# A change to a kernel

A Trainium2 kernel in raw Bass. Each change is traced through the code before it is run; then its result is given, and at the end why.

## The kernel

This version passes the check below. Parts that the changes do not touch are left out, as marked.

~~~python
from contextlib import ExitStack
import concourse.bass as bass
from concourse import mybir
F32 = mybir.dt.float32
BF16 = mybir.dt.bfloat16
I32 = mybir.dt.int32
ALU = mybir.AluOpType
ACT = mybir.ActivationFunctionType
AX = mybir.AxisListType
P = 128
B, T, HID = 4, 512, 512
TOK = B * T
H, D, K = 16, 128, 4
C = H * D
N = B * H
INTER, LUT = 1376, 16
KH = HID // P
OT = (INTER + P - 1) // P
OLAST = INTER - (OT - 1) * P
BLK = 512
NBLK = TOK // BLK
TT = BLK // P
EPS = 1e-5
S2 = 1.0 / D
CH = 16
SUP = 32
CPS = SUP // CH
NCH = T // CH
DH = 64
NP = N * D // DH
KW = 6 * CH
# ... lines 32 to 40 left out
class Steps:
    def __init__(self, sem, per, turn):
        self.sem, self.per, self.turn, self.n = sem, per, turn, 0
    def mark(self, ins):
        ins.then_inc(self.sem, 1)
        self.n += 1
        return self.n
    def wait(self, eng, n):
        eng.wait_ge(self.sem, self.turn * self.per + n)
    def end(self):
        assert self.n == self.per, (self.n, self.per)
class Space:
    def __init__(self, nc, ctx, tag):
        self.nc, self.ctx, self.tag = nc, ctx, tag
    def sb(self, name, shape, dt=F32):
        return self.ctx.enter_context(self.nc.sbuf_tensor(f"{self.tag}_{name}", shape, dt))
# ... lines 57 to 59 left out
    def sem(self, name):
        return self.ctx.enter_context(self.nc.semaphore(f"{self.tag}_{name}"))
    def sems(self, name, n):
        return [self.sem(f"{name}{j}") for j in range(n)]
def identity_step(pool, ident, sem):
    pool.memset(ident[:, :], 0.0).then_inc(sem, 1)
    pool.wait_ge(sem, 1)
    pool.affine_select(out=ident[:, :], in_=ident[:, :], compare_op=ALU.not_equal, fill=1.0, base=0,
                       pattern=[[-1, P]], channel_multiplier=1).then_inc(sem, 1)
def dequantise(nc, wg, wu, wd, lut, gate_idx, up_idx, down_idx, wg_d, wu_d, wd_d):
    with ExitStack() as ctx:
# ... lines 71 to 109 left out
        def _(act):
            for n, (m, src, dst) in enumerate(pieces):
# ... lines 112 to 117 left out
                act.activation(idxb[n % 2][:, 0:w], src, ACT.Copy).then_inc(cast_done, 1)
        @block.vector
        def _(dve):
            dve.wait_ge(lut_in, 16)
            for n, (m, src, dst) in enumerate(pieces):
                w = src.shape[1]
                dve.wait_ge(cast_done, n + 1)
                for k in range(LUT):
# ... lines 126 to 128 left out
                    if k == 0:
                        dve.tensor_scalar(dst, hot[0][:, 0:w], lut_sb[:, 0:1], None, ALU.mult).then_inc(acc_done, 1)
                    else:
                        dve.wait_ge(acc_done, LUT * n + k)
                        dve.scalar_tensor_tensor(dst, hot[k % 2][:, 0:w], lut_sb[:, k:k + 1], dst,
                                                 ALU.mult, ALU.add).then_inc(acc_done, 1)
def ffn(nc, tag, wg, wu, wd, src, dst, load=None):
    with ExitStack() as ctx:
        s_ = Space(nc, ctx, tag)
# ... lines 138 to 140 left out
        xnT = s_.sb("xnT", [P, KH, BLK])
        hT = s_.sb("hT", [P, OT, BLK])
        sil = [s_.sb(f"sil{j}", [P, BLK]) for j in range(2)]
        st = s_.sb("st", [P, TT, 6])
        mv = s_.sb("mv", [P, TT, 2])
        ve = s_.sb("ve", [P, TT])
        half = s_.sb("half", [P, TT])
        rstd = s_.sb("rstd", [P, TT])
        hold = s_.sb("hold", [P, 1])
        ident = s_.sb("ident", [P, P])
        tp = s_.ps("tp", 2)
        pg = s_.ps("pg", 2)
        pu = s_.ps("pu", 2)
        po = s_.ps("po", 2)
        w_in = s_.sem("w_in")
        ident_done = s_.sem("ident_done")
        half_done = s_.sem("half_done")
        x_in = s_.sems("x_in", 2)
        y_out = s_.sems("y_out", 2)
        stats = s_.sem("stats")
        rstd_done = s_.sem("rstd_done")
        xn_done = s_.sem("xn_done")
        tp_done = s_.sem("tp_done")
        tp_free = s_.sem("tp_free")
        gate_done = s_.sem("gate_done")
# ... lines 166 to 169 left out
        y_done = s_.sem("y_done")
        xv = src.rearrange("(b t p) h -> b p t h", t=TT, p=P)
        yv = dst.rearrange("(b t p) h -> b p t h", t=TT, p=P)
# ... lines 173 to 175 left out
        def _(sp):
            if load:
                for w, d in load:
                    sp.dma_start(w[:, :, :], d).then_inc(w_in, 16)
            with sp.Fori(0, NBLK // 2) as i:
                for u in range(2):
                    sp.wait_ge(y_out[u], i * 16)
                    sp.dma_start(x[u][:, :, :], xv[i * 2 + u]).then_inc(x_in[u], 16)
        @block.gpsimd
        def _(pool):
            identity_step(pool, ident, ident_done)
            pool.memset(half[:, :], -0.5).then_inc(half_done, 1)
            pool.wait_ge(half_done, 1)
            with pool.Fori(0, NBLK // 2) as i:
                for u in range(2):
                    pool.wait_ge(stats, (i * 2 + u + 1) * (2 * TT + 1))
                    pool.tensor_tensor(rstd[:, :], ve[:, :], half[:, :], ALU.pow).then_inc(rstd_done, 1)
                    pool.wait_ge(y_done, (i * 2 + u + 1) * TT)
                    pool.dma_start(yv[i * 2 + u], y[u][:, :, :]).then_inc(y_out[u], 16)
            for u in range(2):
                pool.wait_ge(y_out[u], 16 * NBLK // 2)
        @block.tensor
        def _(pe):
            pe.sem_inc(tp_free, BANKS)
            pe.sem_inc(h_done, BANKS)
            pe.wait_ge(ident_done, 2)
            if load:
                pe.wait_ge(w_in, 16 * len(load))
            with pe.Fori(0, NBLK // 2) as i:
                for u in range(2):
                    blk = i * 2 + u
                    pe.wait_ge(xn_done, (blk + 1) * TT)
                    for k in range(KH):
                        pe.wait_ge(tp_free, blk * KH + k + 1)
                        for t in range(TT):
                            last = pe.transpose(tp[k % 2][:, t * P:(t + 1) * P], xn[:, t, k * P:(k + 1) * P], ident[:, :])
                        last.then_inc(tp_done, 1)
                    pe.wait_ge(tp_free, blk * KH + KH + BANKS)
                    for o in range(OT):
# ... lines 215 to 217 left out
                        for k in range(KH):
                            last = pe.matmul(pg[bank][0:m, :], wg[:, k, o * P:o * P + m], xnT[:, k, :],
                                             start=(k == 0), stop=(k == KH - 1))
                        last.then_inc(gate_done, 1)
                        for k in range(KH):
                            last = pe.matmul(pu[bank][0:m, :], wu[:, k, o * P:o * P + m], xnT[:, k, :],
                                             start=(k == 0), stop=(k == KH - 1))
                        last.then_inc(up_done, 1)
                    pe.wait_ge(h_done, blk * OT + OT + BANKS)
                    for t in range(TT):
                        if t >= 2:
                            pe.wait_ge(y_done, blk * TT + t - 1)
                        else:
                            pe.wait_ge(y_done, blk * TT)
                        for o in range(OT):
                            m = P if o < OT - 1 else OLAST
                            last = pe.matmul(po[t % 2][:, :], hT[0:m, o, t * P:(t + 1) * P], wd[0:m, o, :],
                                             start=(o == 0), stop=(o == OT - 1))
                        last.then_inc(o_done, 1)
# ... lines 237 to 251 left out
        def _(dve):
            with dve.Fori(0, NBLK // 2) as i:
                for u in range(2):
# ... lines 255 to 268 left out
                    for t in range(TT):
                        dve.tensor_scalar(xn[:, t, :], x[u][:, t, :], mv[:, t, 0:1], rstd[:, t:t + 1],
                                          ALU.subtract, ALU.mult).then_inc(xn_done, 1)
                    for o in range(OT):
# ... lines 273 to 277 left out
                        dve.tensor_tensor(hT[0:m, o, :], sil[bank][0:m, :], pu[bank][0:m, :], ALU.mult).then_inc(h_done, 1)
                    for t in range(TT):
                        dve.wait_ge(o_done, blk * TT + t + 1)
                        dve.wait_ge(y_out[u], i * 16)
                        dve.scalar_tensor_tensor(y[u][:, t, :], po[t % 2][:, :], 0.5, x[u][:, t, :],
                                                 ALU.mult, ALU.add).then_inc(y_done, 1)
def decays(nc, x1, xnT_d, a_d, beta_d, Wa, ba, Wb, bb):
    with ExitStack() as ctx:
        s_ = Space(nc, ctx, "dc")
        x = [s_.sb(f"x{j}", [P, TT, HID]) for j in range(2)]
        xn = s_.sb("xn", [P, TT, HID])
        xnT = s_.sb("xnT", [P, KH, TOK])
        st = s_.sb("st", [P, TT, 6])
        mv = s_.sb("mv", [P, TT, 2])
        ve = s_.sb("ve", [P, TT])
        half = s_.sb("half", [P, TT])
        rstd = s_.sb("rstd", [P, TT])
        ident = s_.sb("ident", [P, P])
        wa = [s_.sb(f"wa{j}", [P, KH, BLK]) for j in range(2)]
        wb = s_.sb("wb", [P, KH, 2 * H])
        bab = s_.sb("bab", [P, C])
        bbc = s_.sb("bbc", [2 * H, 1])
        RA = 4
        sa = [s_.sb(f"sa{j}", [P, BLK]) for j in range(RA)]
        be = s_.sb("be", [2 * H, B, 2, T])
        tp = s_.ps("tp", 2)
        pa = s_.ps("pa", 4)
        ident_done = s_.sem("ident_done")
        half_done = s_.sem("half_done")
        x_in = s_.sems("x_in", 2)
        w_in = s_.sem("w_in")
        wa_in = s_.sems("wa_in", 2)
        stats = s_.sem("stats")
        rstd_done = s_.sem("rstd_done")
        xn_done = s_.sem("xn_done")
        tp_done = s_.sem("tp_done")
        tp_free = s_.sem("tp_free")
# ... lines 315 to 321 left out
        sig_done = s_.sem("sig_done")
        a_out = s_.sems("a_out", RA)
        xv = x1.rearrange("(b t p) h -> b p t h", t=TT, p=P)
        wav = Wa.rearrange("(k p) c -> p k c", p=P)
        NT = TOK // P
        CB = C // BLK
        block = ctx.enter_context(nc.Block())
        @block.sync
        def _(sp):
            sp.dma_start(x[0][:, :, :], xv[0]).then_inc(x_in[0], 16)
            sp.dma_start(x[1][:, :, :], xv[1]).then_inc(x_in[1], 16)
            sp.dma_start(wb[:, :, :], Wb.rearrange("(k p) c -> p k c", p=P)).then_inc(w_in, 16)
            sp.dma_start(bab[:, :], ba.rearrange("(o c) -> o c", o=1).broadcast_to([P, C])).then_inc(w_in, 16)
            sp.dma_start(bbc[:, :], bb.rearrange("(c o) -> c o", o=1)).then_inc(w_in, 16)
            for u in range(2):
                sp.dma_start(wa[u][:, :, :], wav[:, :, u * BLK:(u + 1) * BLK]).then_inc(wa_in[u], 16)
            for blk in range(2, NBLK):
                sp.wait_ge(xn_done, (blk - 1) * TT)
                sp.dma_start(x[blk % 2][:, :, :], xv[blk]).then_inc(x_in[blk % 2], 16)
            sp.wait_ge(tp_free, NBLK * KH + 2)
            sp.dma_start(xnT_d, xnT[:, :, :]).then_inc(xnT_out, 16)
            sp.wait_ge(nbeta_done, B)
            bv = beta_d.rearrange("(b q) c t -> q b c t", b=B)
            for b in range(B):
                sp.dma_start(bv[:, b, :, 0:T], be[:, b]).then_inc(beta_out, 16)
            for cb in range(CB):
# ... lines 348 to 351 left out
                with sp.Fori(0, NT // RA) as j:
                    for r in range(RA):
                        sp.wait_ge(sig_done, j * RA + (cb * NT + r + 1))
                        sp.dma_start(a_d[r * P:(r + 1) * P, j, cb * BLK:(cb + 1) * BLK], sa[r][:, :])\
                          .then_inc(a_out[r], 16)
            sp.wait_ge(xnT_out, 16)
            sp.wait_ge(beta_out, 16 * B)
            for r in range(RA):
                sp.wait_ge(a_out[r], 16 * CB * NT // RA)
        @block.gpsimd
        def _(pool):
            identity_step(pool, ident, ident_done)
            pool.memset(half[:, :], -0.5).then_inc(half_done, 1)
            pool.wait_ge(half_done, 1)
            for blk in range(NBLK):
                pool.wait_ge(stats, (blk + 1) * (2 * TT + 1))
                pool.tensor_tensor(rstd[:, :], ve[:, :], half[:, :], ALU.pow).then_inc(rstd_done, 1)
        @block.tensor
        def _(pe):
            pe.sem_inc(tp_free, 2)
            pe.sem_inc(sum_done, 4)
            pe.wait_ge(ident_done, 2)
            for blk in range(NBLK):
                pe.wait_ge(xn_done, (blk + 1) * TT)
                for k in range(KH):
                    pe.wait_ge(tp_free, blk * KH + k + 1)
                    for t in range(TT):
                        last = pe.transpose(tp[k % 2][:, t * P:(t + 1) * P], xn[:, t, k * P:(k + 1) * P], ident[:, :])
                    last.then_inc(tp_done, 1)
            pe.wait_ge(tp_free, NBLK * KH + 2)
            pe.wait_ge(w_in, 48)
            for b in range(B):
                if b >= 2:
                    pe.wait_ge(beta_done, b - 1)
                for k in range(KH):
                    last = pe.matmul(tp[b % 2][0:2 * H, :], wb[:, k, :], xnT[:, k, b * T:(b + 1) * T],
                                     start=(k == 0), stop=(k == KH - 1))
                last.then_inc(b_done, 1)
            with pe.Fori(0, CB // 2) as i:
                for u in range(2):
                    pe.wait_ge(wa_in[u], (i + 1) * 16)
                    for t in range(NT):
                        n = (i * 2 + u) * NT + t
                        pe.wait_ge(sum_done, n + 1)
                        for k in range(KH):
                            last = pe.matmul(pa[t % 4][:, :], xnT[:, k, t * P:(t + 1) * P], wa[u][:, k, :],
                                             start=(k == 0), stop=(k == KH - 1))
                        last.then_inc(pa_done, 1)
        @block.scalar
        def _(act):
            for blk in range(NBLK):
                for k in range(KH):
                    act.wait_ge(tp_done, blk * KH + k + 1)
                    act.activation(xnT[:, k, blk * BLK:(blk + 1) * BLK], tp[k % 2][:, :], ACT.Copy).then_inc(tp_free, 1)
            act.wait_ge(w_in, 48)
            for b in range(B):
                act.wait_ge(b_done, b + 1)
                act.activation(be[:, b, 0, :], tp[b % 2][0:2 * H, :], ACT.Sigmoid, bias=bbc[:, 0:1]).then_inc(beta_done, 1)
# ... lines 410 to 417 left out
        def _(dve):
            for blk in range(NBLK):
# ... lines 420 to 423 left out
                steps.wait(dve, n)
                for t in range(TT):
                    m = steps.mark(dve.bn_aggr(mv[:, t, :], st[:, t, :]))
                steps.wait(dve, m)
                steps.mark(dve.tensor_scalar(ve[:, :], mv[:, :, 1], EPS, None, ALU.add))
                steps.end()
                dve.wait_ge(rstd_done, blk + 1)
                if blk:
                    dve.wait_ge(tp_done, blk * KH)
                for t in range(TT):
                    dve.tensor_scalar(xn[:, t, :], x[blk % 2][:, t, :], mv[:, t, 0:1], rstd[:, t:t + 1],
                                      ALU.subtract, ALU.mult).then_inc(xn_done, 1)
            dve.wait_ge(w_in, 48)
            for cb in range(CB):
                with dve.Fori(0, NT // RA) as j:
                    for r in range(RA):
                        dve.wait_ge(pa_done, j * RA + (cb * NT + r + 1))
                        dve.wait_ge(a_out[r], (j + cb * (NT // RA)) * 16)
                        dve.tensor_tensor(sa[r][:, :], pa[r][:, :], bab[:, cb * BLK:(cb + 1) * BLK], ALU.add)\
                           .then_inc(sum_done, 1)
def heads(nc, xnT_d, kq_d, kt_d, v_d, Wqkv, conv):
    with ExitStack() as ctx:
        s_ = Space(nc, ctx, "hd")
        xnT = s_.sb("xnT", [P, KH, TOK])
# ... lines 448 to 450 left out
        ident = s_.sb("ident", [P, P])
        R = 4
        yr = [s_.sb(f"y{j}", [P, T]) for j in range(R)]
        kq = [[s_.sb(f"kq{u}{b}", [P, T, 2]) for b in range(B)] for u in range(2)]
        vr = [s_.sb(f"v{b}", [P, T]) for b in range(B)]
        tr = [s_.sb(f"t{j}", [P, TT, P]) for j in range(B)]
        kp = [s_.sb(f"kp{j}", [P, 3, TT, P], BF16) for j in range(B)]
        kr = [s_.sb(f"kr{j}", [P, TT, P]) for j in range(2)]
        pp = s_.ps("pp", R)
        pt = s_.ps("pt", 2)
        ident_done = s_.sem("ident_done")
        x_in = s_.sem("x_in")
        w_in = s_.sems("w_in", 2)
        cw_in = s_.sem("cw_in")
        cwh_done = s_.sem("cwh_done")
        proj_done = s_.sem("proj_done")
        conv_open = s_.sem("conv_open")
        taps = s_.sem("taps")
        conv_done = s_.sem("conv_done")
# ... lines 470 to 476 left out
        kq_out = [s_.sems(f"kq_out{u}", B) for u in range(2)]
        v_out = s_.sems("v_out", B)
        k_out = s_.sems("k_out", B)
# ... lines 480 to 497 left out
        def _(sp):
            for b in range(B):
                sp.dma_start(xnT[:, :, b * T:(b + 1) * T], xnT_d[:, :, b * T:(b + 1) * T]).then_inc(x_in, 16)
            with sp.Fori(0, H // 2) as i:
                for n in range(NU + LAG_EV):
                    if n < NU and UNITS[n][1] == 2:
                        u, m, b = UNITS[n]
                        sp.wait_ge(silu_done, i * NU + n + 1)
                        sp.dma_start(kq_d[:, b * H + i * 2 + u, 0:T, :], kq[u][b][:, :, :]).then_inc(kq_out[u][b], 16)
                    if n - LAG_K3 in nth and UNITS[n - LAG_K3][1] == 0:
                        u, m, b = UNITS[n - LAG_K3]
                        sp.wait_ge(k3_done, i * NKV + u * B + b + 1)
                        for part in range(3):
                            dst = kt_d[part, 0:T, b, :].rearrange("(t p) (i c) -> i p t c", p=P, c=2 * D)[i]
                            sp.dma_start(dst[:, :, u * D:(u + 1) * D], kp[b][:, part, :, :]).then_inc(k_out[b], 16)
            for b in range(B):
                for u in range(2):
                    sp.wait_ge(kq_out[u][b], 16 * (H // 2))
                sp.wait_ge(k_out[b], 48 * H)
        @block.gpsimd
        def _(pool):
            identity_step(pool, ident, ident_done)
            pool.dma_start(cw[:, :, :, :], conv.rearrange("h p m k -> p h m k")).then_inc(cw_in, 16)
            with pool.Fori(0, H // 2) as i:
                for u in range(2):
                    pool.wait_ge(proj_done, i * NU)
                    pool.dma_start(w[u][:, :, :, :], Wqkv[i * 2 + u]).then_inc(w_in[u], 16)
                for u in range(2):
                    for b in range(B):
                        pool.wait_ge(v_free, i * NKV + u * B + b + 1)
                        dst = v_d[0:T, b, :].rearrange("(t p) (h c) -> h p t c", p=P, c=D)
                        pool.dma_start(dst[i * 2 + u], tr[b][:, :, :]).then_inc(v_out[b], 16)
            for b in range(B):
                pool.wait_ge(v_out[b], 16 * H)
        @block.tensor
        def _(pe):
            pe.sem_inc(conv_done, R)
            pe.wait_ge(ident_done, 2)
            pe.wait_ge(x_in, 16 * B)
            with pe.Fori(0, H // 2) as i:
                for n in range(NU):
                    u, m, b = UNITS[n]
                    if m == 0 and b == 0:
                        pe.wait_ge(w_in[u], (i + 1) * 16)
                    pe.wait_ge(conv_done, i * NU + n + 1)
                    for k in range(KH):
                        last = pe.matmul(pp[n % R][:, :], w[u][:, m, k, :], xnT[:, k, b * T:(b + 1) * T],
                                         start=(k == 0), stop=(k == KH - 1))
                    last.then_inc(proj_done, 1)
                    if n - LAG_TR in nth:
# ... lines 548 to 550 left out
                        for t in range(TT):
                            last = pe.transpose(pt[j % 2][:, t * P:(t + 1) * P],
                                                result(n - LAG_TR)[:, t * P:(t + 1) * P], ident[:, :])
                        last.then_inc(tr_done, 1)
        @block.scalar
        def _(act):
# ... lines 557 to 565 left out
            with act.Fori(0, H // 2) as i:
                for n in range(NU):
                    u, m, b = UNITS[n]
                    if m == 0 and b == 0:
                        act.wait_ge(conv_done, i * NU + R)
                        act.activation(cwh[u][:, :, :], cw[:, bass.ds(i * 2 + u, 1), :, :].rearrange("p o m k -> p (o m) k"),
                                       ACT.Copy).then_inc(cwh_done, 1)
# ... lines 573 to 596 left out
        def _(dve):
            with dve.Fori(0, H // 2) as i:
                for n in range(NU):
# ... lines 600 to 602 left out
                    for j in range(1, K):
                        ins = dve.scalar_tensor_tensor(y[:, j:T], p[:, 0:T - j], cwh[u][:, m, K - 1 - j:K - j],
# ... lines 605 to 620 left out
def scan(nc, kq_d, kt_d, v_d, a_d, beta_d, g_d, z_d, w_d, o_d):
    with ExitStack() as ctx:
        s_ = Space(nc, ctx, "sc")
# ... lines 624 to 633 left out
        g2 = [s_.sb(f"g2{j}", [P, CH + 1, 2, CH]) for j in range(2)]
        z = s_.sb("z", [P, CH, 2, DH])
        zq = s_.sb("zq", [P, CH, DH])
        base = s_.sb("base", [P, CH, DH])
        pk = s_.sb("pk", [P, CH, DH])
        hist = s_.sb("hist", [P, CH * (CH + 1) // 2, DH])
# ... lines 640 to 653 left out
        kq_in = s_.sems("kq_in", 2)
        kt_in = s_.sem("kt_in")
        a_in = s_.sems("a_in", 2)
        g2_in = s_.sems("g2_in", 2)
        g_done = s_.sem("g_done")
        gs_done = s_.sem("gs_done")
        gs_out = s_.sems("gs_out", 2)
        z_done = s_.sem("z_done")
        zs_done = s_.sem("zs_done")
        z_out = s_.sems("z_out", 4)
        z_in = s_.sem("z_in")
        w_out = s_.sems("w_out", 3)
# ... lines 666 to 669 left out
        o_out = s_.sem("o_out")
        step = s_.sem("step")
        w_in = s_.sem("w_in")
# ... lines 673 to 676 left out
        S_dec = s_.sem("S_dec")
        S_done = s_.sem("S_done")
        LOOP = 8
        TURNS = NCH // LOOP
        GB = N * SUP // SBLK
# ... lines 682 to 691 stand in the diff
        ov_d = o_d.rearrange("t b (q d) -> (b q) t d", d=DH)
        block = ctx.enter_context(nc.Block())
        def load_chunk(sp, u, t0):
            sp.dma_start(av[u][:, :, :], av_d[:, bass.ds(t0, CH), :]).then_inc(a_in[u], 16)
            sp.dma_start(vv[u][:, :, :], vv_d[:, bass.ds(t0, CH), :]).then_inc(a_in[u], 16)
            sp.dma_start(bt[u][:, :, :], beta_d[:, :, bass.ds(t0, CH)]).then_inc(a_in[u], 16)
        def load_kt(sp, t0):
            for r, parts in STACK:
                for part in range(parts):
                    lo = r + part * CH
                    sp.dma_start(kt[lo:lo + CH, :, :].rearrange("s n d -> s (n d)"),
                                 kt_d[part, bass.ds(t0, CH)].rearrange("t b c -> t (b c)")).then_inc(kt_in, 16)
        def load_g(sp, u, par, j):
            for half in range(2):
                for q in range(2):
                    src = gdv[par, j * CH:(j + 1) * CH, q, :, j * CH:(j + 1) * CH].rearrange("t n s -> n t s")
                    dst = g2[u][half:P:2, q:q + CH, 1 - q, :]
                    sp.dma_start(dst, src).then_inc(g2_in[u], 16)
        @block.sync
        def _(sp):
            sp.dma_start(kq[0][:, :, :, :], kq_d[:, :, 0:SUP, :]).then_inc(kq_in[0], 16)
            load_chunk(sp, 0, 0)
            sp.dma_start(kq_d[:, :, T:T + SUP, :], kq_d[:, :, 0:SUP, :]).then_inc(pad_done, 16)
            for d in (a_d, v_d):
                sp.dma_start(d[T:T + CH], d[0:CH]).then_inc(pad_done, 16)
            sp.dma_start(beta_d[:, :, T:T + CH], beta_d[:, :, 0:CH]).then_inc(pad_done, 16)
# ... lines 718 to 725 left out
            with sp.Fori(0, TURNS) as i:
                for cc in range(LOOP):
# ... lines 728 to 745 left out
                    if j == CPS - 1:
# ... lines 747 to 752 left out
                        for m in range(2):
                            sp.wait_ge(gs_out[m], (i * SPT + cc // CPS + 2) * (16 * GB // 2))
                        load_g(sp, nu, (cc // CPS + 1) % 2, 0)
                    for part in range(3):
                        if part < 2:
                            sp.wait_ge(wp_done, c * 2 + (part + 1))
                        else:
                            sp.wait_ge(step, c * STEP + (W_END + 2))
                        sp.dma_start(w_d[part * CH:(part + 1) * CH, :].rearrange("s (p d) -> p s d", d=DH),
                                     wp[:, part, :, :]).then_inc(w_out[part], 16)
                    for part, (r, copies) in enumerate(STACK):
                        sp.wait_ge(w_out[part], c * 16 + 16)
                        for lo in range(r, r + copies * CH, CH):
                            sp.dma_start(wt[lo:lo + CH, :, :].rearrange("s n d -> s (n d)"),
                                         w_d[part * CH:(part + 1) * CH, :]).then_inc(w_in, 16)
# ... lines 768 to 773 left out
        def _(act):
            def g_banks(sup):
                for m in range(GB):
                    act.wait_ge(g_done, sup * GB + m + 1)
                    act.wait_ge(gs_out[m % 2], sup * (16 * GB // 2) + 16 * (m // 2))
                    act.activation(gs[m % 2][:, :], pG[m % 2][0:2 * SUP, :], ACT.Copy).then_inc(gs_done, 1)
            g_banks(0)
            with act.Fori(0, TURNS) as i:
                for cc in range(LOOP):
                    c = i * LOOP + cc
                    if cc % CPS == CPS - 1:
# ... lines 785 to 795 stand in the diff
                    act.wait_ge(step, c * STEP + W_END)
                    act.wait_ge(w_out[0], c * 16)
                    act.activation(wp[:, 0, :, :], w_at(CH - 1), ACT.Copy).then_inc(wp_done, 1)
                    act.wait_ge(step, c * STEP + (W_END + 1))
                    act.wait_ge(w_out[1], c * 16)
                    act.activation(wp[:, 1, :, :], pk[:, :, :], ACT.Copy).then_inc(wp_done, 1)
                    q_terms(CH - 2)
                    q_terms(CH - 1)
                    for m in range(NSB):
# ... lines 805 to 808 left out
                        act.activation(za[32 * q:32 * q + 32, mm * NPB:(mm + 1) * NPB, :].rearrange("p n d -> p (n d)"),
                                       pz[m % 2][0:32, :], ACT.Copy).then_inc(zs_done, 1)
# ... lines 811 to 815 left out
        def _(pe):
            def g_banks(sup, par):
                for m in range(GB):
# ... lines 819 to 822 left out
                    for n in range(GN):
                        x = kq[par][:, m * GN + n, :, :]
                        last = pe.matmul(pG[m % 2][0:2 * SUP, n * SUP:(n + 1) * SUP], x.rearrange("p t a -> p (t a)"), x[:, :, 0],
                                         start=True, stop=True)
                    last.then_inc(g_done, 1)
# ... lines 828 to 831 left out
            with pe.Fori(0, TURNS) as i:
                for cc in range(LOOP):
# ... lines 834 to 849 left out
                    def update(m):
                        if m >= 2:
                            pe.wait_ge(S_done, c * NSB + m - 1)
                        for n in range(NPB):
                            nn = m * NPB + n
                            last = pe.matmul(pU[m % 2][:, n * D:(n + 1) * D], kt[0:KW, nn, :], wt[0:KW, nn, :],
                                             start=True, stop=True)
                        last.then_inc(U_done, 1)
                    def project(m):
                        pe.wait_ge(S_done, c * NSB + m + 1)
                        if m >= 2:
                            pe.wait_ge(zs_done, (c + 1) * NSB + m - 1)
                        else:
                            pe.wait_ge(zs_done, (c + 1) * NSB)
                        for n in range(NPB):
                            nn = m * NPB + n
                            last = pe.matmul(pz[m % 2][0:32, n * D:(n + 1) * D],
                                             kq[par1][:, nn, j1 * CH:(j1 + 1) * CH, :].rearrange("p t a -> p (t a)"), S[:, nn, :],
                                             start=True, stop=True)
                        last.then_inc(z_done, 1)
# ... lines 870 to 929 left out
        def _(dve):
            dve.wait_ge(start, 5)
            with dve.Fori(0, TURNS) as i:
                for cc in range(LOOP):
# ... lines 934 to 938 left out
                    n = st.mark(dve.tensor_tensor(pk[:, :, :], z[:, :, 0, :], nbA[:, :, :], ALU.mult))
                    st.wait(dve, n)
                    n = st.mark(dve.tensor_tensor(base[:, :, :], pk[:, :, :], vv[u][:, :, :], ALU.add))
                    dve.wait_ge(g2_in[u], (i * 4 + cc // 2 + 1) * 64)
                    for t in range(CH):
                        w = w_at(t)
                        if t:
                            st.wait(dve, n)
                            st.mark(dve.tensor_tensor(w[:, 0:t, :], w_at(t - 1), mid(av[u][:, t, :], 1, t), ALU.mult))
                            st.wait(dve, red)
                            n = st.mark(dve.scalar_tensor_tensor(w[:, t, :], rk[:, :], bt[u][:, 1, t:t + 1], base[:, t, :],
                                                                 ALU.mult, ALU.add))
                        st.wait(dve, n)
                        if t < CH - 1:
                            dst = pk[:, 0:t + 1, :] if t else rk[:, :].unsqueeze(1)
                            red = st.mark(dve.tensor_tensor(dst, w, mid(g2[u][:, t + 1, 1, 0:t + 1], 2, DH), ALU.mult))
                            if t:
                                st.wait(dve, red)
                                red = st.mark(dve.tensor_reduce(rk[:, :], pk[:, 0:t + 1, :].rearrange("p s d -> p d s"),
                                                                AX.X, ALU.add))
                    assert st.n == W_END
                    def bank(m):
                        return S[:, m * NPB:(m + 1) * NPB, :].rearrange("p n d -> p (n d)")
                    def decay(banks):
                        for m in banks:
                            dve.wait_ge(A_done, c * NSB + m + 1)
                            dve.tensor_tensor(bank(m), bank(m), pA[m % 2][:, :], ALU.mult).then_inc(S_dec, 1)
                    decay(range(0, 2))
                    dve.wait_ge(wp_done, c * 2 + 1)
                    st.mark(dve.tensor_tensor(pk[:, :, :], w_at(CH - 1), wp[:, 0, :, :], ALU.subtract))
                    decay(range(2, 4))
                    dve.wait_ge(wp_done, c * 2 + 2)
                    dve.wait_ge(w_out[2], c * 16)
                    st.mark(dve.tensor_tensor(wp[:, 2, :, :], pk[:, :, :], wp[:, 1, :, :], ALU.subtract))
# ... lines 973 to 987 stand in the diff
    with ExitStack() as ctx:
        s_ = Space(nc, ctx, "ao")
        wg = s_.sb("wg", [P, KH, C])
# ... lines 991 to 997 stand in the diff
        st = s_.sb("st", [P, H, 6])
        mv = s_.sb("mv", [P, H, 2])
        ve = s_.sb("ve", [P, H])
        half = s_.sb("half", [P, H])
# ... lines 1002 to 1015 stand in the diff
        rstd_done = s_.sem("rstd_done")
        on_done = s_.sem("on_done")
        g_done = s_.sem("g_done")
        t_done = s_.sem("t_done")
        sig_done = s_.sem("sig_done")
        aff_done = s_.sem("aff_done")
        gated = s_.sem("gated")
        p_done = s_.sem("p_done")
        y_done = s_.sem("y_done")
        y_out = s_.sem("y_out")
        ov = o_d.rearrange("(t p) b c -> b p t c", p=P)
        xv = x1.rearrange("(b t p) h -> b p t h", t=TT, p=P)
        yv = x2.rearrange("(b t p) h -> b p t h", t=TT, p=P)
        STATS = 2 * H + 1
# ... lines 1030 to 1048 stand in the diff
            pool.memset(half[:, :], -0.5).then_inc(half_done, 1)
            pool.wait_ge(half_done, 1)
            with pool.Fori(0, B) as b:
                for t in range(TT):
                    pool.wait_ge(stats, (b * TT + t + 1) * STATS)
                    pool.tensor_tensor(rstd[:, :], ve[:, :], half[:, :], ALU.pow).then_inc(rstd_done, 1)
                pool.wait_ge(y_done, b * TT + TT)
                pool.dma_start(yv[b], x[:, :, :]).then_inc(y_out, 16)
# ... lines 1057 to 1131 stand in the diff
        return nc.dram_tensor(name, tuple(shape), dt, kind="Internal").ap()
    ffn_d = [scratch(n + "_d", s) for n, s in ffn_w]
    x1, x2 = scratch("x1_d", [TOK, HID]), scratch("x2_d", [TOK, HID])
    xnT_d = scratch("xnT_d", [P, KH, TOK])
    a_d, v_d = (scratch(n, [T + CH, B, C]) for n in ("a_d", "v_d"))
    kt_d = scratch("kt_d", [3, T, B, C], BF16)
    o_d = scratch("o_d", [T, B, C])
    beta_d = scratch("beta_d", [NP, 2, T + CH])
    kq_d = scratch("kq_d", [P, N, T + SUP, 2])
    z_d = scratch("z_d", [4, 2 * CH, N * D // 4])
    w_d = scratch("w_d", [3 * CH, N * D], BF16)
# ... lines 1143 to 1146 left out
    def first(wg, wu, wd):
        dequantise(nc, wg, wu, wd, t["lut"], t["gate_idx"], t["up_idx"], t["down_idx"], *ffn_d)
        ffn(nc, "f1", wg, wu, wd, t["x"], x1)
    def second(wg, wu, wd):
        ffn(nc, "f2", wg, wu, wd, x2, t["out"], load=list(zip((wg, wu, wd), ffn_d)))
    with_weights("m1", first)
    decays(nc, x1, xnT_d, a_d, beta_d, t["Wa"], t["ba"], t["Wb"], t["bb"])
    heads(nc, xnT_d, kq_d, kt_d, v_d, t["Wqkv"], t["conv"])
    scan(nc, kq_d, kt_d, v_d, a_d, beta_d, g_d, z_d, w_d, o_d)
    attn_out(nc, x1, xnT_d, o_d, x2, t["Wg"], t["Wo"], t["ln_w"], t["ln_b"])
    with_weights("m2", second)
def kernel(**inputs):
# ... lines 1159 to 1162 left out
    per_head = lambda W: W.reshape(H, D, KH, P).transpose(0, 3, 2, 1)
# ... lines 1164 to 1181 left out
~~~

## The check

Each version is built for the chip and then run in the instruction-level simulator with its race detector on. The run must end, and the outputs must be finite and agree with the reference within bounds. A version can fail by a data race, a semaphore race, a deadlock, NaN or inf, wrong values, a read of memory that it has not written, or a refusal by the build. The simulator fills memory that was never written with NaN and refuses most reads of bytes that still belong to an earlier tile. The race detector takes semaphore waits and drains, with what follows from them, as order. Queue order serves between TensorE's matmuls and transposes, except in the row-tile case below; on another engine it does not order a compute instruction's write after an earlier compute instruction's read, whatever the distance. It also counts as data races, when nothing orders them, two engines on one PSUM bank and 32-partition quadrant, reads included; two matmuls from different row tiles of one tiling mode into one bank and quadrant; and two Pool instructions in which different Q7 cores both read or both write the same 16 partitions, the cores being counted from each operand's start partition. A wait on an engine's compute instruction covers its earlier compute instructions. Most reads of SBUF or PSUM bytes last written under another tensor's name are refused, padding included.

## Change 1, to the kernel above

~~~diff
--- before.py
+++ after.py
@@ -682,10 +682,12 @@
         GN = SBLK // SUP
         PREP = CH + 7
         W_END = 3 + 4 * (CH - 2) + 2
-        STEP = W_END + 2 + CH - 1
+        STEP = W_END + 2 + CH
         SPT = LOOP // CPS
+        def terms(t):
+            return hist[:, t * (t + 1) // 2:(t + 1) * (t + 2) // 2, :]
         def w_at(t):
-            return hist[:, t * (t + 1) // 2:(t + 1) * (t + 2) // 2, :] if t else base[:, 0:1, :]
+            return terms(t) if t else base[:, 0:1, :]
         gdv = g_d
         av_d = a_d.rearrange("t b (q d) -> (b q) t d", d=DH)
         vv_d = v_d.rearrange("t b (q d) -> (b q) t d", d=DH)
@@ -785,11 +787,9 @@
                         g_banks(i * SPT + cc // CPS + 1)
                     def q_terms(t):
                         for x in range(t + 1):
-                            dst = w_at(t)[:, x, :] if t else o[:, 0, :]
-                            ins = act.activation(dst, w_at(t)[:, x, :], ACT.Copy, scale=g2[cc % 2][:, t + 1, 0, x:x + 1])
+                            ins = act.activation(terms(t)[:, x, :], w_at(t)[:, x, :], ACT.Copy, scale=g2[cc % 2][:, t + 1, 0, x:x + 1])
                         ins.then_inc(pq_done, 1)
                     act.wait_ge(g2_in[cc % 2], (i * 4 + cc // 2 + 1) * 64)
-                    act.wait_ge(o_out, c * 16)
                     for t in range(CH - 2):
                         act.wait_ge(step, c * STEP + 4 * t + 4)
                         q_terms(t)
@@ -973,15 +973,16 @@
                     decay(range(4, NSB))
                     def q_sum(t):
                         dve.wait_ge(pq_done, c * CH + t + 1)
-                        st.mark(dve.tensor_reduce(o[:, t, :], w_at(t).rearrange("p s d -> p d s"), AX.X, ALU.add))
-                    BETWEEN = 12
+                        st.mark(dve.tensor_reduce(o[:, t, :], terms(t).rearrange("p s d -> p d s"), AX.X, ALU.add))
+                    BETWEEN = 13
+                    dve.wait_ge(o_out, c * 16)
                     for m in range(NSB):
                         dve.wait_ge(U_done, c * NSB + m + 1)
                         dve.wait_ge(S_dec, c * NSB + m + 1)
                         dve.tensor_tensor(bank(m), bank(m), pU[m % 2][:, :], ALU.add).then_inc(S_done, 1)
                         if m < BETWEEN:
-                            q_sum(m + 1)
-                    for t in range(BETWEEN + 1, CH):
+                            q_sum(m)
+                    for t in range(BETWEEN, CH):
                         q_sum(t)
                     st.end()
 def attn_out(nc, x1, xnT_d, o_d, x2, Wg, Wo, ln_w, ln_b):
@@ -991,7 +992,7 @@
         wo = s_.sb("wo", [P, H, HID])
         lnw = s_.sb("lnw", [P, 1])
         lnb = s_.sb("lnb", [P, 1])
-        o = [s_.sb(f"o{j}", [P, TT, C]) for j in range(2)]
+        o = s_.sb("o", [P, TT, C])
         oT = s_.sb("oT", [P, H, T])
         xnT = s_.sb("xnT", [P, KH, T])
         x = s_.sb("x", [P, TT, HID])
@@ -1002,14 +1003,17 @@
         rstd = s_.sb("rstd", [P, H])
         hold = s_.sb("hold", [P, 1])
         ident = s_.sb("ident", [P, P])
-        gg = [s_.sb(f"g{j}", [P, T]) for j in range(2)]
+        gg = s_.sb("g", [P, H, T])
         pg = s_.ps("pg", 2)
         pt = s_.ps("pt", 2)
         po = s_.ps("po", 2)
         ident_done = s_.sem("ident_done")
         half_done = s_.sem("half_done")
-        w_in = s_.sem("w_in")
-        o_in = s_.sems("o_in", 2)
+        ln_in = s_.sem("ln_in")
+        wg_in = s_.sems("wg_in", TT)
+        wo_in = s_.sem("wo_in")
+        o_in = s_.sem("o_in")
+        o0_in = s_.sems("o0_in", TT)
         xT_in = s_.sem("xT_in")
         x_in = s_.sem("x_in")
         stats = s_.sem("stats")
@@ -1030,19 +1034,25 @@
         block = ctx.enter_context(nc.Block())
         @block.sync
         def _(sp):
-            sp.dma_start(lnw[:, :], ln_w.rearrange("(c o) -> c o", o=1)).then_inc(w_in, 16)
-            sp.dma_start(lnb[:, :], ln_b.rearrange("(c o) -> c o", o=1)).then_inc(w_in, 16)
-            sp.dma_start(wg[:, :, :], Wg.rearrange("(k p) c -> p k c", p=P)).then_inc(w_in, 16)
-            sp.dma_start(wo[:, :, :], Wo.rearrange("(k p) c -> p k c", p=P)).then_inc(w_in, 16)
-            with sp.Fori(0, B // 2) as i:
-                for u in range(2):
-                    b = i * 2 + u
-                    sp.wait_ge(t_done, i * (2 * H))
-                    sp.dma_start(o[u][:, :, :], ov[b]).then_inc(o_in[u], 16)
-                    sp.wait_ge(g_done, b * H)
-                    sp.dma_start(xnT[:, :, :], xnT_d[:, :, bass.ds(b * T, T)]).then_inc(xT_in, 16)
-                    sp.wait_ge(y_out, b * 16)
-                    sp.dma_start(x[:, :, :], xv[b]).then_inc(x_in, 16)
+            sp.dma_start(o[:, 0, :], o_d[0:P, 0, :]).then_inc(o0_in[0], 16)
+            sp.dma_start(xnT[:, :, :], xnT_d[:, :, 0:T]).then_inc(xT_in, 16)
+            wgv = Wg.rearrange("(k p) c -> p k c", p=P)
+            for q in range(TT):
+                sp.dma_start(wg[:, :, q * C // TT:(q + 1) * C // TT], wgv[:, :, q * C // TT:(q + 1) * C // TT])\
+                  .then_inc(wg_in[q], 16)
+                if q:
+                    sp.dma_start(o[:, q, :], o_d[q * P:(q + 1) * P, 0, :]).then_inc(o0_in[q], 16)
+            sp.dma_start(lnw[:, :], ln_w.rearrange("(c o) -> c o", o=1)).then_inc(ln_in, 16)
+            sp.dma_start(lnb[:, :], ln_b.rearrange("(c o) -> c o", o=1)).then_inc(ln_in, 16)
+            sp.dma_start(x[:, :, :], xv[0]).then_inc(x_in, 16)
+            sp.dma_start(wo[:, :, :], Wo.rearrange("(k p) c -> p k c", p=P)).then_inc(wo_in, 16)
+            with sp.Fori(1, B) as b:
+                sp.wait_ge(g_done, b * H)
+                sp.dma_start(xnT[:, :, :], xnT_d[:, :, bass.ds(b * T, T)]).then_inc(xT_in, 16)
+                sp.wait_ge(t_done, b * H)
+                sp.dma_start(o[:, :, :], ov[b]).then_inc(o_in, 16)
+                sp.wait_ge(y_out, b * 16)
+                sp.dma_start(x[:, :, :], xv[b]).then_inc(x_in, 16)
         @block.gpsimd
         def _(pool):
             identity_step(pool, ident, ident_done)
@@ -1057,75 +1067,94 @@
             pool.wait_ge(y_out, 16 * B)
         @block.tensor
         def _(pe):
-            pe.sem_inc(gated, 2)
+            def gates(b, waits):
+                for h in range(H):
+                    if waits and h % TT == 0:
+                        pe.wait_ge(wg_in[h // TT], 16)
+                    pe.wait_ge(sig_done, b * H + h + 1)
+                    for k in range(KH):
+                        last = pe.matmul(pg[h % 2][:, :], wg[:, k, h * D:(h + 1) * D], xnT[:, k, :],
+                                         start=(k == 0), stop=(k == KH - 1))
+                    last.then_inc(g_done, 1)
+            def project(b):
+                pe.wait_ge(on_done, (b * TT + TT) * H)
+                for h in range(H):
+                    pe.wait_ge(aff_done, b * H + h + 1)
+                    for t in range(TT):
+                        last = pe.transpose(pt[h % 2][:, t * P:(t + 1) * P], o[:, t, h * D:(h + 1) * D], ident[:, :])
+                    last.then_inc(t_done, 1)
+                pe.wait_ge(gated, b * H + H)
+                for t in range(TT):
+                    if t >= 2:
+                        pe.wait_ge(y_done, b * TT + t - 1)
+                    else:
+                        pe.wait_ge(y_done, b * TT)
+                    for h in range(H):
+                        last = pe.matmul(po[t % 2][:, :], oT[:, h, t * P:(t + 1) * P], wo[:, h, :],
+                                         start=(h == 0), stop=(h == H - 1))
+                    last.then_inc(p_done, 1)
+            pe.sem_inc(sig_done, 2)
+            pe.sem_inc(aff_done, 2)
             pe.wait_ge(ident_done, 2)
-            pe.wait_ge(w_in, 64)
-            with pe.Fori(0, B // 2) as i:
-                for u in range(2):
-                    b = i * 2 + u
-                    pe.wait_ge(xT_in, b * 16 + 16)
-                    pe.wait_ge(on_done, (b * TT + TT) * H)
-                    for h in range(H):
-                        pe.wait_ge(gated, b * H + h + 1)
-                        for k in range(KH):
-                            last = pe.matmul(pg[h % 2][:, :], wg[:, k, h * D:(h + 1) * D], xnT[:, k, :],
-                                             start=(k == 0), stop=(k == KH - 1))
-                        last.then_inc(g_done, 1)
-                        for t in range(TT):
-                            last = pe.transpose(pt[h % 2][:, t * P:(t + 1) * P], o[u][:, t, h * D:(h + 1) * D], ident[:, :])
-                        last.then_inc(t_done, 1)
-                    pe.wait_ge(gated, b * H + H + 2)
-                    for t in range(TT):
-                        if t >= 2:
-                            pe.wait_ge(y_done, b * TT + t - 1)
-                        else:
-                            pe.wait_ge(y_done, b * TT)
-                        for h in range(H):
-                            last = pe.matmul(po[t % 2][:, :], oT[:, h, t * P:(t + 1) * P], wo[:, h, :],
-                                             start=(h == 0), stop=(h == H - 1))
-                        last.then_inc(p_done, 1)
+            pe.wait_ge(xT_in, 16)
+            gates(0, True)
+            pe.wait_ge(wo_in, 16)
+            with pe.Fori(0, B - 1) as b:
+                project(b)
+                pe.wait_ge(xT_in, b * 16 + 32)
+                gates(b + 1, False)
+            project(B - 1)
         @block.scalar
         def _(act):
-            act.wait_ge(w_in, 64)
+            act.wait_ge(ln_in, 32)
             with act.Fori(0, B) as b:
                 for h in range(H):
                     act.wait_ge(g_done, b * H + h + 1)
-                    act.wait_ge(gated, b * H + h + 1)
-                    act.activation(gg[h % 2][:, :], pg[h % 2][:, :], ACT.Sigmoid).then_inc(sig_done, 1)
+                    act.wait_ge(gated, b * H)
+                    act.activation(gg[:, h, :], pg[h % 2][:, :], ACT.Sigmoid).then_inc(sig_done, 1)
+                for h in range(H):
                     act.wait_ge(t_done, b * H + h + 1)
                     act.wait_ge(p_done, b * TT)
                     act.activation(oT[:, h, :], pt[h % 2][:, :], ACT.Identity, bias=lnb[:, 0:1], scale=lnw[:, 0:1])\
                        .then_inc(aff_done, 1)
         @block.vector
         def _(dve):
-            with dve.Fori(0, B // 2) as i:
-                for u in range(2):
-                    b = i * 2 + u
-                    dve.wait_ge(o_in[u], i * 16 + 16)
-                    for t in range(TT):
-                        s = Steps(stats, STATS, b * TT + t)
-                        for h in range(H):
-                            n = s.mark(dve.bn_stats(st[:, h, :], o[u][:, t, h * D:(h + 1) * D]))
-                        s.wait(dve, n)
-                        dve.memset(hold[:, :], 0.0)
-                        for h in range(H):
-                            n = s.mark(dve.bn_aggr(mv[:, h, :], st[:, h, :]))
-                        s.wait(dve, n)
-                        s.mark(dve.tensor_scalar(ve[:, :], mv[:, :, 1], EPS / S2, None, ALU.add))
-                        s.end()
-                        dve.wait_ge(rstd_done, b * TT + t + 1)
-                        for h in range(H):
-                            blk = o[u][:, t, h * D:(h + 1) * D]
-                            dve.tensor_scalar(blk, blk, mv[:, h, 0:1], rstd[:, h:h + 1], ALU.subtract, ALU.mult)\
-                               .then_inc(on_done, 1)
-                    for h in range(H):
-                        dve.wait_ge(sig_done, b * H + h + 1)
-                        dve.wait_ge(aff_done, b * H + h + 1)
-                        dve.tensor_tensor(oT[:, h, :], oT[:, h, :], gg[h % 2][:, :], ALU.mult).then_inc(gated, 1)
-                    dve.wait_ge(x_in, b * 16 + 16)
-                    for t in range(TT):
-                        dve.wait_ge(p_done, b * TT + t + 1)
-                        dve.tensor_tensor(x[:, t, :], x[:, t, :], po[t % 2][:, :], ALU.add).then_inc(y_done, 1)
+            def normalise(b, t):
+                s = Steps(stats, STATS, b * TT + t)
+                for h in range(H):
+                    n = s.mark(dve.bn_stats(st[:, h, :], o[:, t, h * D:(h + 1) * D]))
+                s.wait(dve, n)
+                dve.memset(hold[:, :], 0.0)
+                for h in range(H):
+                    n = s.mark(dve.bn_aggr(mv[:, h, :], st[:, h, :]))
+                s.wait(dve, n)
+                s.mark(dve.tensor_scalar(ve[:, :], mv[:, :, 1], EPS / S2, None, ALU.add))
+                s.end()
+                dve.wait_ge(rstd_done, b * TT + t + 1)
+                for h in range(H):
+                    blk = o[:, t, h * D:(h + 1) * D]
+                    dve.tensor_scalar(blk, blk, mv[:, h, 0:1], rstd[:, h:h + 1], ALU.subtract, ALU.mult)\
+                       .then_inc(on_done, 1)
+            def gate(b):
+                for h in range(H):
+                    dve.wait_ge(aff_done, b * H + h + 3)
+                    dve.tensor_tensor(oT[:, h, :], oT[:, h, :], gg[:, h, :], ALU.mult).then_inc(gated, 1)
+                dve.wait_ge(x_in, b * 16 + 16)
+            def residual(b, t):
+                dve.wait_ge(p_done, b * TT + t + 1)
+                dve.tensor_tensor(x[:, t, :], x[:, t, :], po[t % 2][:, :], ALU.add).then_inc(y_done, 1)
+            for t in range(TT):
+                dve.wait_ge(o0_in[t], 16)
+                normalise(0, t)
+            with dve.Fori(0, B - 1) as b:
+                gate(b)
+                dve.wait_ge(o_in, b * 16 + 16)
+                for t in range(TT):
+                    normalise(b + 1, t)
+                    residual(b, t)
+            gate(B - 1)
+            for t in range(TT):
+                residual(B - 1, t)
 def program(nc, t):
     ffn_w = [("wg", [P, KH, INTER]), ("wu", [P, KH, INTER]), ("wd", [P, OT, HID])]
     def scratch(name, shape, dt=F32):
~~~

### Trace

1. The diff, hunk by hunk.
   - Scan constants: `STEP` goes from `W_END + 2 + CH - 1` to `W_END + 2 + CH`. New `terms(t)` slices `hist`, and `w_at(0)` stays `base`.
   - `q_terms`: ACT writes `terms(t)`, and its wait on `o_out` goes.
   - `q_sum`: DVE reduces `terms(t)` for t = 0..15, `BETWEEN` is 13, and DVE gains `wait_ge(o_out, c * 16)`.
   - `attn_out` buffers: one `o`, and `gg` of `[P, H, T]`. Semaphores `ln_in`, `wg_in[4]`, `wo_in`, `o_in`, `o0_in[4]`.
   - SP: block 0 loads are split out before the loop, then `Fori(1, B)`.
   - PE: `gates` and `project`, with preloads of 2 on `sig_done` and `aff_done` in place of `gated`.
   - ACT: all sigmoids first, then all affines.
   - DVE: `normalise`, `gate` and `residual`, with `normalise(b + 1, t)` ahead of `residual(b, t)`.
   - The GpSimd loop, printed at lines 1049 to 1056, is not touched.

2. Scan step count. Marks up to `W_END`: t=0 ends at 3, t=1..14 add 4 each (56), t=15 adds 2, so 61. The two subtracts give 63. `q_sum` runs m = 0..12 and then 13..15, which is 16 marks if NSB is at least 13. NSB is defined in left-out lines; with N = 64 and four heads per bank it would be 16. The total is 79 = 61 + 2 + 16, so `st.end()` holds.

3. Is `hist` slot 0 safe? `terms(0)` is `hist[:, 0:1, :]`, and `terms(1)` starts at slot 1, so there is no overlap. The last slice, t=15, is 120:136 of 136 slots. ACT writes slot 0 after `act.wait_ge(step, c * STEP + 4)`. That wait covers every DVE instruction of chunk c-1, the old `q_sum(0)` read included. DVE reads slot 0 after `pq_done >= c*16 + 1`. `base` is rewritten in the next chunk by DVE, which has already waited for `pq_done` through t=15. Closed.

4. Is `o` in scan safe without ACT's wait? ACT no longer writes `o`. DVE waits `o_out >= c*16` before its first `q_sum`. The DMA that stores `o` is in left-out lines. DVE meets its wait later in the chunk than ACT met the old one, so the printed lines show no new cycle.

5. `attn_out` space, per partition: `o` falls from 64 to 32 KiB and `gg` grows from 4 to 32 KiB, 68 to 64 in all. No growth.

6. SP loads. `wg` slice q covers columns 512q to 512q+511, which are heads 4q to 4q+3; `gates(0, True)` waits `wg_in[h // TT]` at h = 0, 4, 8, 12. `o[:, q, :]` takes tokens qP to qP+P-1 of block 0, matching `ov`'s `(t p)` order. In the loop at b=1, `g_done >= 16` frees `xnT` and `t_done >= 16` frees `o`. The transposes behind `t_done` followed `on_done >= 64`, so DVE's reads and writes of `o` are over. `y_out >= 16` frees `x`. Each shared DMA semaphore has its earlier 16 consumed before the next DMA is issued: the `xT_in` load of b=1 follows gates that waited for 16, and the `x` load follows `y_out`, behind DVE's wait on `x_in`. Closed.

7. PE and ACT counts at block 0. With a preload of 2, `gates` at h=2 waits `sig_done >= 3`, that is, the sigmoid of h=0 out of `pg[0]`. `project` at h=2 waits `aff_done >= 3`, the affine of h=0 out of `pt[0]`. DVE's `gate` waits `aff_done >= h + 3`, the affine of head h; it also covers the sigmoids, which are earlier ACT instructions. `gated` has no preload now, and PE waits `b*H + H`, which agrees. For block 1 ACT waits `gated >= 16` before rewriting `gg`, and `p_done >= 4` before `oT`. Closed.

8. DVE before its loop. For t = 0..3, `normalise(0, t)` raises `stats` to (t+1)*33, with STATS = 33. GpSimd waits `(b * TT + t + 1) * STATS` = 33, 66, 99, 132, and answers with `rstd_done` 1 to 4. After its fourth `pow`, GpSimd comes to `pool.wait_ge(y_done, b * TT + TT)`, that is `y_done >= 4`, still in its b=0 trip.

9. DVE loop, b=0. `gate(0)` completes: aff_done reaches 18 and `x_in` is 16. `dve.wait_ge(o_in, 16)` completes: SP's b=1 trip needs g_done 16 and t_done 16, both reached. Then comes `normalise(1, 0)`. Its bn_stats, bn_aggr and `ve` write bring `stats` to 165, and DVE executes `dve.wait_ge(rstd_done, b * TT + t + 1)` with b=1, t=0: `rstd_done >= 5`.

10. Who gives the fifth `rstd_done`? Only the GpSimd `tensor_tensor(... ALU.pow)` of its b=1, t=0 trip. GpSimd is still in front of `wait_ge(y_done, 4)`. `y_done` comes only from `residual`, and `residual(0, 0)` stands after `normalise(1, 0)` on DVE. So `y_done` is 0, DVE waits for GpSimd and GpSimd waits for DVE. In the old order all four residual adds of block b came before the statistics of block b+1, so this pool wait was satisfiable.

11. Can another engine break the cycle? PE in `project(0)` fills `po` for t=0 and t=1 (p_done 2), then waits `y_done >= 1` at t=2, so it stops too. SP waits `y_out >= 16`, which needs the pool's store behind the same wait. ACT waits for `g_done` 17. None of them increments `rstd_done` or `y_done`.

12. Is anything met earlier? In `normalise`, the wait on the bn_stats marks covers the previous round's `mv` and `rstd` reads before bn_aggr rewrites `mv`. The wait on `rstd_done` orders GpSimd's read of `ve` before DVE's next `ve` write, and the `stats` wait orders DVE's reads of `rstd` before GpSimd rewrites it. Sigmoid reads and PE writes of a `pg` bank are separated by `sig_done`. The printed lines show no race before the stall.

13. Weighing: steps 2 to 7 close. Steps 9 and 10 give a cycle that does not depend on timing: DVE at `rstd_done >= 5` and GpSimd at `y_done >= 4`, in the first trip of the new DVE loop. The forecast is a hang in `attn_out`.

Verdict before the run: it deadlocks (chance of passing: 2 in 100).

### Result

The version deadlocked.

~~~text
DeadlockException: Deadlock detected!
simulate(): machine quiescent with 52 timeline(s) still parked — deadlock:
  core 0 I-14125: parked on SemWait { wait: SyncWait { sync_type: semaphore, id: 244, ant_name: Some("ao_y_done"), wait_mode: sem_ge_reg, wait_value: None, wait_reg: Some("PE_tmp_14122") }, receive_overhead_ns: 29 }
  core 0 I-14444: parked on SemWait { wait: SyncWait { sync_type: semaphore, id: 238, ant_name: Some("ao_g_done"), wait_mode: sem_ge_reg, wait_value: None, wait_reg: Some("Activation_tmp_14441") }, receive_overhead_ns: 4 }
  core 0 I-14913: parked on SemWait { wait: SyncWait { sync_type: semaphore, id: 236, ant_name: Some("ao_rstd_done"), wait_mode: sem_ge_reg, wait_value: None, wait_reg: Some("DVE_tmp_14910") }, receive_overhead_ns: 7 }
[cut]
~~~

## Trying a fix

Step 10 found it: `ao_rstd_done` is DVE's wait for 5; `ao_y_done` is PE's for 1 and `ao_g_done` Activation's for 17, both step 11. GpSimd's wait for `y_done` 4 is cut. GpSimd must serve block b+1's powers before storing block b.

~~~diff
--- before.py
+++ after.py
@@ -1059,10 +1059,16 @@
             pool.memset(half[:, :], -0.5).then_inc(half_done, 1)
             pool.wait_ge(half_done, 1)
-            with pool.Fori(0, B) as b:
+            def powers(b):
                 for t in range(TT):
                     pool.wait_ge(stats, (b * TT + t + 1) * STATS)
                     pool.tensor_tensor(rstd[:, :], ve[:, :], half[:, :], ALU.pow).then_inc(rstd_done, 1)
+            def store(b):
                 pool.wait_ge(y_done, b * TT + TT)
                 pool.dma_start(yv[b], x[:, :, :]).then_inc(y_out, 16)
+            powers(0)
+            with pool.Fori(0, B - 1) as b:
+                powers(b + 1)
+                store(b)
+            store(B - 1)
             pool.wait_ge(y_out, 16 * B)
         @block.tensor
~~~

`powers(1)` follows DVE's four normalisations, so `rstd_done` reaches 8 and the residual adds bring `y_done` to 4. Then `store(0)` frees `x` before DVE's `gate(1)` waits for `x_in` 32. Totals stay 16 powers and four stores, and no space is added. The risk is a race the hang hid, in the later blocks; the printed waits close, so passing is likely. Chance of passing: 87 in 100.

The patched version stopped with an error in the simulator.

~~~text
RuntimeError: Attempt to update semaphore #107 f2_tp_free but uncleared and last updated by dq_acc_done
~~~

### A second try, on top of the first

The first fault is gone: the run now reaches the second `ffn`. Its message says `f2_tp_free` received #107, last used by `dq_acc_done` and uncleared. The change added eight semaphores to `attn_out`: eleven for weights, `ln` and `o`, where `w_in` and `o_in` were three. The first message gave `ao_y_done` 244, so `y_out` is likely 245. Ten names then fill 246 to 255; `tp_free`, the twelfth, takes a used number. The Trainium skill's overview gives 256 per core. With eight fewer, `f2`'s fourteen printed names and likely four left-out ones would end at 255. A repair must return to three. Two alternating `w_in` semaphores carry the staggered loads, SP waiting for each pair's earlier group, so later increments follow the counted ones; `o_in` stays. Reuse of numbers by `f2` is avoided, not cleared.

~~~diff
--- before.py
+++ after.py
@@ -1010,9 +1010,6 @@
         ident_done = s_.sem("ident_done")
         half_done = s_.sem("half_done")
-        ln_in = s_.sem("ln_in")
-        wg_in = s_.sems("wg_in", TT)
-        wo_in = s_.sem("wo_in")
+        w_in = s_.sems("w_in", 2)
         o_in = s_.sem("o_in")
-        o0_in = s_.sems("o0_in", TT)
         xT_in = s_.sem("xT_in")
         x_in = s_.sem("x_in")
@@ -1035,16 +1032,20 @@
         @block.sync
         def _(sp):
-            sp.dma_start(o[:, 0, :], o_d[0:P, 0, :]).then_inc(o0_in[0], 16)
+            sp.dma_start(o[:, 0, :], o_d[0:P, 0, :]).then_inc(w_in[0], 16)
             sp.dma_start(xnT[:, :, :], xnT_d[:, :, 0:T]).then_inc(xT_in, 16)
             wgv = Wg.rearrange("(k p) c -> p k c", p=P)
             for q in range(TT):
+                if q >= 2:
+                    sp.wait_ge(w_in[q % 2], 32 * (q // 2))
                 sp.dma_start(wg[:, :, q * C // TT:(q + 1) * C // TT], wgv[:, :, q * C // TT:(q + 1) * C // TT])\
-                  .then_inc(wg_in[q], 16)
+                  .then_inc(w_in[q % 2], 16)
                 if q:
-                    sp.dma_start(o[:, q, :], o_d[q * P:(q + 1) * P, 0, :]).then_inc(o0_in[q], 16)
-            sp.dma_start(lnw[:, :], ln_w.rearrange("(c o) -> c o", o=1)).then_inc(ln_in, 16)
-            sp.dma_start(lnb[:, :], ln_b.rearrange("(c o) -> c o", o=1)).then_inc(ln_in, 16)
+                    sp.dma_start(o[:, q, :], o_d[q * P:(q + 1) * P, 0, :]).then_inc(w_in[q % 2], 16)
+            sp.wait_ge(w_in[0], 64)
+            sp.dma_start(lnw[:, :], ln_w.rearrange("(c o) -> c o", o=1)).then_inc(w_in[0], 16)
+            sp.dma_start(lnb[:, :], ln_b.rearrange("(c o) -> c o", o=1)).then_inc(w_in[0], 16)
             sp.dma_start(x[:, :, :], xv[0]).then_inc(x_in, 16)
-            sp.dma_start(wo[:, :, :], Wo.rearrange("(k p) c -> p k c", p=P)).then_inc(wo_in, 16)
+            sp.wait_ge(w_in[1], 64)
+            sp.dma_start(wo[:, :, :], Wo.rearrange("(k p) c -> p k c", p=P)).then_inc(w_in[1], 16)
             with sp.Fori(1, B) as b:
                 sp.wait_ge(g_done, b * H)
@@ -1077,5 +1078,6 @@
                 for h in range(H):
                     if waits and h % TT == 0:
-                        pe.wait_ge(wg_in[h // TT], 16)
+                        q = h // TT
+                        pe.wait_ge(w_in[q % 2], 32 * (q // 2 + 1))
                     pe.wait_ge(sig_done, b * H + h + 1)
                     for k in range(KH):
@@ -1105,5 +1107,5 @@
             pe.wait_ge(xT_in, 16)
             gates(0, True)
-            pe.wait_ge(wo_in, 16)
+            pe.wait_ge(w_in[1], 80)
             with pe.Fori(0, B - 1) as b:
                 project(b)
@@ -1113,5 +1115,5 @@
         @block.scalar
         def _(act):
-            act.wait_ge(ln_in, 32)
+            act.wait_ge(w_in[0], 96)
             with act.Fori(0, B) as b:
                 for h in range(H):
@@ -1151,5 +1153,5 @@
                 dve.tensor_tensor(x[:, t, :], x[:, t, :], po[t % 2][:, :], ALU.add).then_inc(y_done, 1)
             for t in range(TT):
-                dve.wait_ge(o0_in[t], 16)
+                dve.wait_ge(w_in[t % 2], 32 * (t // 2 + 1))
                 normalise(0, t)
             with dve.Fori(0, B - 1) as b:
~~~

`attn_out` is back to three semaphores for these loads, so `f2` should get the numbers it had in the passing kernel. `w_in[0]` is counted at 32, 64 and 96, `w_in[1]` at 32, 64 and 80; each later group is issued after SP's wait for the earlier one. SP's new waits need only DMAs, so they add no cycle. No space is added. The risk left is a race in the second `ffn` or one reported late. Chance of passing: 90 in 100.

The patched version passed the check.

The pass confirms both patches together, in the simulator only; the patched version was not run on a chip. It does not prove the four left-out `f2` semaphores, a guess. Both faults are cured, with more order than needed: SP holds back later loads, and DVE waits for a `wg` piece with each `o` piece. The second try's sentence "A repair must return to three" is too strict, since numbers saved in other blocks would serve as well. One way to save four of the eight is a single semaphore for `ident_done` and `half_done`, with PE's wait for `ident_done` 2 and GpSimd's wait for `half_done` 1 both raised to 3.

## Why change 1 failed

The deciding rule is from the code: each queue stops at an unmet wait, and no other instruction supplies the increment. Before the change DVE and GpSimd both finished block b before starting block b+1, which kept the GpSimd wait satisfiable. The Trainium skill's hang page lists unsatisfiable semaphore waits as a cause of kernel hangs, so a chip would hang too (not run).

The second fault has its own rule, taken from the simulator's refusal: a semaphore that an earlier name has counted on may not be updated under a new name until it is cleared. A wait for at least a count could otherwise be met by the old count. Before the change the program asked for fewer semaphores, and no such update was refused.

The trace in hindsight. The forecast of a hang was right, and by the real cause. Steps 8 to 10 decided it, and step 11 accounts for the other engines that the message shows parked.

The trace missed the second fault, which the hang hid. Step 1 lists the new semaphores and step 5 counts bytes, but no step counts semaphores.

Step 6 has one false sentence: "Each shared DMA semaphore has its earlier 16 consumed before the next DMA is issued". The `lnw` and `lnb` loads share `ln_in` with no wait between them. It is harmless, because ACT waits for the full 32.

Step 2 inferred NSB = 16, which left-out lines define, and step 4 rested on an unprinted store of `o`. The patched version keeps the changed scan lines and passed, so the check found nothing against either; the value of NSB itself stays unprinted.

To carry over. When one engine's loop is reordered so that work of block b+1 precedes the last work of block b, check every untouched partner loop for a wait on block b's end that stands ahead of the increments now needed for block b+1. When a change adds semaphores, count them over the whole program, as one counts bytes.
